# A change to a kernel

A Trainium2 kernel in raw Bass. Each change is traced through the code before it is run; then its result is given, and at the end why.

## The inputs

From the reference program:

~~~python
kernel_name = 'mk_gnn_resnorm_d2_gnn_r8_a703b8'
~~~

The reference program's inputs, by name, type and shape:

~~~text
x: float32 [6250, 160]
src: int32 [200000]
dst: int32 [200000]
edge_attr_16: float32 [200000, 16]
edge_attr_32: float32 [200000, 32]
edge_attr_4: float32 [200000, 4]
node_vec1: float32 [6250, 1]
L0_gnn_W1: float32 [64, 8, 64]
L0_gnn_W2: float32 [32, 8, 64]
L0_gnn_W3: float32 [64, 8, 32]
L0_gnn_W4: float32 [32, 8, 32]
L0_gnn_Wm: float32 [160, 160]
L0_gnn_bm: float32 [160]
L0_gnn_Wu: float32 [320, 160]
L0_gnn_bu: float32 [160]
L1_gnn_Wfc1: float32 [16, 64]
L1_gnn_Wfc2: float32 [64, 192]
L1_gnn_Wsc0: float32 [64, 64]
L1_gnn_Wsc1: float32 [32, 32]
L1_gnn_Wl1_0: float32 [64, 64]
L1_gnn_Wl1_1: float32 [32, 32]
L1_gnn_Wl2_s: float32 [96, 64]
L1_gnn_Wl2_v: float32 [96, 32]
L1_gnn_Wa: float32 [96, 1]
~~~

## The kernel

This version passes the check below. Parts that the changes do not touch are left out, as marked.

~~~python
import concourse.bass as bass
from concourse import mybir
from contextlib import ExitStack
import numpy as np
fp32 = mybir.dt.float32
bf16 = mybir.dt.bfloat16
i32 = mybir.dt.int32
ALU = mybir.AluOpType
ACT = mybir.ActivationFunctionType
AX = mybir.AxisListType
P = 128
N_NODES = 6250
# ... lines 13 to 41 left out
QUAD = 4
# ... lines 43 to 55 left out
        self.tiles = -(-N_EDGES // P)
# ... lines 57 to 64 left out
    def sb(n, s, d=fp32):
        return ctx.enter_context(nc.sbuf_tensor(f"{stage}{g.name}_{n}", s, d))
    def sem(n):
        return nc.alloc_semaphore(name=f"{stage}{g.name}_{n}")
# ... lines 69 to 74 left out
    row = P * g.tile_cols if g.by_tile else g.buckets
# ... lines 76 to 87 left out
        R.earlier = sb("earlier", [P, GROUPS, P], bf16)
# ... lines 89 to 92 left out
        R.ps_t, R.ps_eq, R.ps_g, R.ps_h, R.ps_s = banks
# ... lines 94 to 129 left out
        last = nc.vector.tensor_tensor(
            tile[:, par, :, :], R.digits[:, d, bass.ds(step * GROUPS, GROUPS)].unsqueeze(2).broadcast_to([P, GROUPS, size]),
            C["iota"][:, 0:size].unsqueeze(1).broadcast_to([P, GROUPS, size]), ALU.is_equal)
# ... lines 133 to 138 left out
        last = nc.tensor.matmul(R.ps_h[:, q, :, :], hi, lo, start=start and q == 0, stop=stop and q == Q - 1)
# ... lines 140 to 152 left out
        for par in range(2):
# ... lines 154 to 193 left out
        for par in range(2):
# ... lines 195 to 209 left out
        for par in range(2):
# ... lines 211 to 218 left out
        tiles = P * g.tile_cols
# ... lines 220 to 277 left out
        for par in range(2):
# ... lines 279 to 284 left out
        for par in range(2):
# ... lines 286 to 323 left out
        for par in range(2):
# ... lines 325 to 408 left out
def load_attributes(engine, S, parts, t, r, size=CHUNK):
    for dram, at in parts:
# ... lines 411 to 425 left out
        at = bass.ds(c * CHUNK, CHUNK)
# ... lines 427 to 442 left out
def load_rank_constants(nc, ctx, sem, A, ident, ident16, iota, first, stage=""):
    G0, G1 = A["groupings"]
    def sb(n, s, d=fp32):
        return ctx.enter_context(nc.sbuf_tensor(stage + n, s, d))
# ... lines 447 to 453 left out
    sums = {n: sb(n, [P, P]) for n in (() if first else ("all_groups", "groups_before", "digits_before"))}
# ... lines 455 to 458 left out
    consts += [(ident, A["ident"]), (iota, A["iota"])] if first else [(not_earlier32, A["not_earlier"]), (tile_end, A["tile_end"])]
# ... lines 460 to 474 left out
def gnn_kernel(nc, A, out, scratch):
    D0 = 160
    NS, NV = 64, 32
    VG = 4
# ... lines 479 to 486 left out
    rec0, rec1, f_tab, base_tab = scratch["rec0"], scratch["rec1"], scratch["f"], scratch["base"]
    outer = ExitStack()
    with outer:
# ... lines 490 to 495 left out
        sb = sb_in(outer)
# ... lines 497 to 500 left out
        ident = sb("ident", [P, P])
# ... lines 502 to 518 left out
        with nc.cleanup_on_exit(), ExitStack() as ctx:
            sb, ps = sb_in(ctx), ps_in(ctx)
            def sem(n):
                return nc.alloc_semaphore(name=n)
# ... lines 523 to 532 left out
            with ExitStack() as pro:
                sb, ps = sb_in(pro), ps_in(pro)
                FULL, REST = TILES // P, TILES % P
# ... lines 536 to 550 left out
                one = sb("one", [P, 1])
                all_ones = sb("all_ones", [P, P])
                before = sb("before", [P, P])
# ... lines 554 to 580 left out
                with nc.Block() as block:
# ... lines 582 to 721 left out
                    def _(act):
                        act.wait_ge(s_local_ps, 1)
                        nc.scalar.copy(loc[:, :], ps_x[:, :, :].rearrange("p a b -> p (a b)")[:, 0:TILES]).then_inc(s_local, 1)
                        for b in range(BLOCKS):
                            act.wait_ge(s_rel_ps, b + 1)
                            rows = P if b < FULL else REST
# ... lines 728 to 737 left out
                    def _(pe):
                        def rows_of(tile, b):
                            rows = P if b < FULL else REST
                            return tile[0:rows, b, :], rows
                        pe.wait_ge(s_bucket_t, 1)
                        for b in range(BLOCKS):
                            cols, rows = rows_of(bucket_t, b)
# ... lines 745 to 747 left out
                        for k in range(SRC_BUCKETS):
                            pe.wait_ge(s_in, k + 1)
                            for b in range(BLOCKS):
                                rows = P if b < FULL else REST
# ... lines 752 to 756 left out
                        for b in range(BLOCKS):
                            cols, rows = rows_of(local_t, b)
# ... lines 759 to 765 left out
                        for b in range(BLOCKS):
                            rows = P if b < FULL else REST
# ... lines 768 to 784 left out
            with ExitStack() as main:
# ... lines 786 to 805 left out
                ps_m = [ps(f"ps_m{b}", [P, 512]) for b in range(4)]
                ps_at = ps("ps_at", [P, 512])
                s_w, s_set = sem("w"), sem("set")
# ... lines 809 to 812 left out
                s_at, s_sel, s_xt_ps, s_y, s_ev = sem("at"), sem("sel"), sem("xt_ps"), sem("y"), sem("ev")
# ... lines 814 to 829 left out
                QB, QR = QUADS // P, QUADS % P
# ... lines 831 to 837 left out
                with nc.Block() as block:
# ... lines 839 to 1047 left out
                    def _(act):
# ... lines 1049 to 1115 left out
                        for c, table in enumerate((src_q, dst_q)):
                            for b in range(QB + 1):
                                rows = P if b < QB else QR
# ... lines 1119 to 1122 left out
                    def _(pe):
# ... lines 1124 to 1130 left out
                        def product(bank, at, rows, cols, source, weights):
                            return nc.tensor.matmul(bank[:, at:at + cols.stop - cols.start], source[rows, :], weights[rows, cols], start=True, stop=True,
                                                    tile_position=(rows.start, 0))
# ... lines 1134 to 1194 left out
                        for c in range(2):
                            flat = by_node[:, c, :, :].rearrange("p c w -> p (c w)")[:, 0:4 * QUAD_EDGES].rearrange("p (b e) -> p b e", e=QUAD_EDGES)
                            for b in range(QB + 1):
                                rows = P if b < QB else QR
# ... lines 1199 to 1210 left out
        with nc.cleanup_on_exit(), ExitStack() as ctx:
            sb, ps = sb_in(ctx), ps_in(ctx)
            def sem(n):
                return nc.alloc_semaphore(name=n)
# ... lines 1215 to 1225 left out
            with nc.Block() as block:
# ... lines 1227 to 1241 left out
                def _(act):
# ... lines 1243 to 1247 left out
                    def copy(w, r):
                        act.wait_ge(s_tp, w + 1)
                        nc.scalar.copy(acc_a[:, bass.ds(w * P, P)], ps_ta[r][:, 0:P]).then_inc(s_ta, 1)
# ... lines 1251 to 1257 left out
                def _(dve):
# ... lines 1259 to 1282 left out
                    def copy(w, r):
                        dve.wait_ge(s_tp, w + 1)
                        nc.vector.tensor_copy(acc_b[:, bass.ds(w * P, P)], ps_tb[r][0:NV + 1, 0:P]).then_inc(s_tb, 1)
# ... lines 1286 to 1289 left out
                def _(pe):
# ... lines 1291 to 1304 left out
                    def turn(w, r, first):
# ... lines 1306 to 1309 left out
                        nc.tensor.transpose(ps_tb[r][0:NV + 1, 0:P], acc[:, w, P:W1_], ident[:, :]).then_inc(s_tp, 1)
                    for w in range(NODE_TILES):
                        turn(w, w % 2, w < 2)
        with nc.cleanup_on_exit(), ExitStack() as ctx:
            sb, ps = sb_in(ctx, "any_"), ps_in(ctx, "any_")
            def sem(n):
                return nc.alloc_semaphore(name="any_" + n)
            C = load_rank_constants(nc, ctx, sem, A, ident, ident16, iota, False, "any_")
# ... lines 1318 to 1357 left out
        with nc.cleanup_on_exit(), ExitStack() as ctx:
            sb, ps = sb_in(ctx, "z_"), ps_in(ctx, "z_")
            def sem(n):
                return nc.alloc_semaphore(name="z_" + n)
            RING = 2 * GPB0
# ... lines 1363 to 1391 left out
            s_zero, s_w, s_prep, s_dve = (sem(n) for n in ("zero", "w", "prep", "dve"))
# ... lines 1393 to 1412 left out
            with nc.Block() as block:
                @block.sync
                def _(sp):
                    with sp.If(edges_out_of_order(sp) > 0):
# ... lines 1417 to 1424 left out
                        sp.wait_ge(s_zero, 5)
# ... lines 1426 to 1435 left out
                        for tile, dram in pieces:
                            sp.dma_start(tile, dram).then_inc(s_w, 16)
                        sp.dma_start(factor[:, :], A["factor0"]).then_inc(s_w, 16)
# ... lines 1439 to 1446 left out
                def _(pool):
                    with pool.If(edges_out_of_order(pool) > 0):
                        rounds = rounds_of(pool, 0)
                        for tile in (w_es, w_ex, w_ey, w_ez, w_nz):
                            nc.gpsimd.memset(tile[:], 0.0).then_inc(s_zero, 1)
# ... lines 1452 to 1465 left out
                def _(dve):
                    with dve.If(edges_out_of_order(dve) > 0):
# ... lines 1468 to 1520 left out
                        dve.wait_ge(s_w, 16 * 14)
# ... lines 1522 to 1540 left out
                def _(act):
                    with act.If(edges_out_of_order(act) > 0):
                        rounds = rounds_of(act, 0)
                        def evacuate(t, h, g):
# ... lines 1545 to 1549 left out
                            rows = slice(g * VG * 8, (g + 1) * VG * 8)
                            nc.scalar.copy(za[:, h, :, rows].rearrange("p b (v m) -> p b v m", v=VG), ps_a[:, g % 2, :, 0:8 * 24].rearrange("p v (m b) -> p b v m", b=24)).then_inc(s_za, 1)
                            nc.scalar.copy(zb[:, h, :, :, rows], ps_b[:, g % 2, 0:2 * P].rearrange("p (s r b) -> p s b r", s=2, b=4)).then_inc(s_zb, 1)
                        def copy_out(k):
                            act.wait_ge(s_win, k + 1)
                            act.wait_ge(s_o_ps, k + 3)
                            nc.scalar.copy(o_sb[:, 0:D0 + 1], ps_o[:, 0:D0 + 1]).then_inc(s_o, 1)
# ... lines 1557 to 1640 left out
        with ExitStack() as ctx:
# ... lines 1642 to 1669 left out
            ps_t = [ps(f"ps_t{r}", [P, 512]) for r in range(2)]
# ... lines 1671 to 1673 left out
            s_zero, s_scaled, s_wc_ps, s_wc = (sem(n) for n in ("zero", "scaled", "wc_ps", "wc"))
# ... lines 1675 to 1679 left out
            s_t, s_x1t = sem("t"), sem("x1t")
            s_f, s_fo, s_bo = sem("f"), sem("fo"), sem("bo")
            s_st = [sem(f"st{r}") for r in range(2)]
            s_w = sem("w")
            with nc.Block() as block:
                @block.sync
                def _(sp):
                    sp.wait_ge(s_zero, 2)
# ... lines 1688 to 1695 left out
                    for tile, dram in pieces:
                        sp.dma_start(tile, dram).then_inc(s_w, 16)
# ... lines 1698 to 1702 left out
                    def store(t, r):
# ... lines 1704 to 1706 left out
                        sp.dma_start(f_tab[at, :], f_out[:, r, :]).then_inc(s_st[r], 16)
# ... lines 1708 to 1726 left out
                def _(pool):
                    nc.gpsimd.memset(wn_a[:, :], 0.0).then_inc(s_zero, 1)
                    nc.gpsimd.memset(wn_b[:, :], 0.0).then_inc(s_zero, 1)
# ... lines 1730 to 1740 left out
                def _(dve):
                    nc.vector.memset(eps[:, :], 1e-5)
                    dve.wait_ge(s_w, WEIGHTS)
# ... lines 1744 to 1748 left out
                    def update(t, r):
# ... lines 1750 to 1757 left out
                        dve.wait_ge(s_w, WEIGHTS)
# ... lines 1759 to 1791 left out
                def _(act):
# ... lines 1793 to 1795 left out
                    def transposed(j, r):
                        act.wait_ge(s_t, j + 1)
                        nc.scalar.copy(x1t[:, r, :, :], ps_t[r][:, 0:2 * P].rearrange("p (a n) -> p a n", a=2)).then_inc(s_x1t, 1)
                    def products(t, r, first):
# ... lines 1800 to 1803 left out
                        nc.scalar.activation(f_out[:, r, :], ps_f[r][:, 0:D0], ACT.Copy, scale=vec[:, bass.ds(j, 1)]).then_inc(s_fo, 1)
# ... lines 1805 to 1824 left out
                def _(pe):
                    pe.wait_ge(s_w, WEIGHTS)
# ... lines 1827 to 1842 left out
                    def transposes(j, r, first):
# ... lines 1844 to 1846 left out
                        nc.tensor.transpose(ps_t[r][:, 0:P], x1[:, r, 0:P], ident[:, :])
                        nc.tensor.transpose(ps_t[r][:, P:2 * P], x1[:, r, NV:D0], ident[:, :]).then_inc(s_t, 1)
# ... lines 1849 to 1877 left out
        with ExitStack() as ctx:
            sb, ps, sem = sb_in(ctx, "q_"), ps_in(ctx, "q_"), sem_in(ctx, "q_")
            AHEAD, BATCH = 4, 2 * QUAD
            RING = 2 * AHEAD
            PAIRS = BATCH // 2
            BATCHES = TILES // BATCH
            ROUNDS = BATCHES // AHEAD
# ... lines 1885 to 1891 stand in the diff
            in_last = sb("in_last", [P, 1])
            tile_slot = sb("tile_slot", [1, NODES_OUT], i32)
            counted = sb("counted", [P, 3], bf16)
            zero = sb("zero", [P, 1])
            a16 = sb("a16", [P, AHEAD, 2, QUAD * 16])
            a4 = sb("a4", [P, AHEAD, 2, QUAD * 4])
            index = sb("index", [P, AHEAD, BATCH], i32)
# ... lines 1899 to 1905 stand in the diff
            full = sb("full", [P, 4, W1_])
            ta = sb("ta", [P, 4, 4, 32])
            tb = sb("tb", [P, 2, 4, 32])
# ... lines 1909 to 1911 left out
            stats = sb("stats", [P, 6])
            mean_var = sb("mean_var", [P, 2])
# ... lines 1914 to 1921 stand in the diff
            s_zero, s_w, s_prep, s_scaled, s_cnt, s_clean = (sem(n) for n in ("zero", "w", "prep", "scaled", "cnt", "clean"))
            s_a16 = [sem(f"a16_{h}") for h in range(AHEAD)]
# ... lines 1924 to 1935 stand in the diff
            with nc.Block() as block:
                @block.sync
                def _(sp):
                    of16 = A["edge_attr_16"].rearrange("p t w -> (p t) w").rearrange("(j p v) w -> p j (v w)", p=P, v=QUAD)
# ... lines 1940 to 1946 stand in the diff
                        reached(sp, s_oh, k - AHEAD + 1)
                        sp.dma_start(a4[:, h, :, :], of4[:, bass.ds(k * 2, 2), :]).then_inc(s_a4[h], 16)
                    def load_base(i):
                        reached(sp, s_y, i)
# ... lines 1951 to 1954 left out
                    for h in range(AHEAD):
                        load_scalars(0, h)
# ... lines 1957 to 1963 stand in the diff
                    sp.dma_start(tile_slot[:, :], A["tile_slot"]).then_inc(s_w, 16)
                    S_, V_, A_ = A["Wl2_s"], A["Wl2_v"], A["Wa"]
                    al = D0
                    pieces = [(wl2[0:64, C0, 0:64], S_[0:64, :]), (wl2[0:64, C0, al:al + 1], A_[0:64, :]),
# ... lines 1968 to 1971 left out
                              (wl2[MORE:MORE + NV, CB0, 128:160], V_[64:96, :]), (wl2[P - 1:P, CB0, al + 1:al + 2], A["ident"][0:1, 0:1]),
                              (wl2[MORE:MORE + NV, CBZ, 0:64], S_[64:96, :]), (wl2[MORE:MORE + NV, CBZ, al:al + 1], A_[64:96, :]),
                              (factor2[:, :], A["factor2"])]
                    for tile, dram in pieces:
                        sp.dma_start(tile, dram).then_inc(s_w, 16)
# ... lines 1977 to 1997 left out
                def _(pool):
                    def gather(t, i):
                        n = t * RING + i
                        reached(pool, s_msg, n - RING + 1)
                        if i % 2 == 0:
# ... lines 2003 to 2009 stand in the diff
                    with pool.Fori(1, ROUNDS) as t:
                        for i in range(RING):
# ... lines 2012 to 2018 stand in the diff
                    nc.vector.memset(counted[:, 2:3], 0.0).then_inc(s_prep, 1)
                    nc.vector.memset(zero[:, :], 0.0).then_inc(s_prep, 1)
                    nc.vector.memset(ps_m[:, :], 0.0).then_inc(s_clean, 1)
                    def onehots(t, h):
                        k = t * AHEAD + h
                        reached(dve, s_m, (k - AHEAD + 1) * 2)
# ... lines 2025 to 2029 left out
                        dve.wait_ge(s_hot, k + 1)
                        dve.wait_ge(s_a4[h], (t + 1) * 16)
# ... lines 2032 to 2037 stand in the diff
                        dve.wait_ge(s_fg[i], (t + 1) * (16 * QUAD))
                        dve.wait_ge(s_wt, k * 2 + g + 1)
                        w = ps_w[:, g, :, :, :].rearrange("p v b w -> p (v b) w")
                        at = slice(g * QUAD, (g + 1) * QUAD)
                        for part, c in enumerate((0, 64)):
                            nc.vector.tensor_tensor(prod[:, h % 2, at, part, 0:NS], w[:, :, c:c + NS], fg[:, i, :, 0:NS], ALU.mult)
                        for part, c in enumerate((128, 160)):
                            last = nc.vector.tensor_tensor(prod[:, h % 2, at, part, NS:D0].rearrange("p v (i u) -> p v i u", u=NV),
                                                           w[:, :, c:c + NV].unsqueeze(2).broadcast_to([P, QUAD, 3, NV]),
                                                           fg[:, i, :, NS:D0].rearrange("p v (i u) -> p v i u", u=NV), ALU.mult)
                        last.then_inc(s_msg, 1)
                    def add(j):
# ... lines 2050 to 2052 left out
                        for c in range(2):
                            reached(dve, s_add, j * 2 + c)
# ... lines 2055 to 2057 left out
                            nc.vector.scalar_tensor_tensor(at, ps_m[:, 0:W1_], split_q[:, c, bass.ds(j, 1)], at, ALU.mult, ALU.add).then_inc(s_add, 1)
# ... lines 2059 to 2064 left out
                    def finish(i):
# ... lines 2066 to 2078 left out
                        dve.wait_ge(s_w, WEIGHTS)
                        dve.wait_ge(s_bn, i + 1)
                        nc.vector.bn_aggr(mean_var[:, :], stats[:, :]).then_inc(s_var, 1)
                    def normalise(i):
                        dve.wait_ge(s_std, i + 1)
                        nc.vector.reciprocal(rstd[:, :], std[:, :]).then_inc(s_rstd, 1)
                        reached(dve, s_out, i * 16)
                        dve.wait_ge(s_rstd, i + 1)
                        nc.vector.tensor_scalar(x2[:, :], y[:, :], mean_var[:, 0:1], rstd[:, :], ALU.subtract, ALU.mult).then_inc(s_x2, 1)
                    def iteration(t, tile=None, before=None, last=False):
                        for h in range(AHEAD):
                            k = t * AHEAD + h
                            message(t, h, 0)
                            if not (isinstance(k, int) and k == 0):
                                add(k * 2 - 1)
                            message(t, h, 1)
# ... lines 2095 to 2106 stand in the diff
                    nc.vector.tensor_copy(counted[:, 1:2], in_last[:, :]).then_inc(s_cnt, 1)
                    dve.wait_ge(s_prep, 4)
                    iteration(0)
# ... lines 2110 to 2115 left out
                    normalise(ROUNDS - 3)
                    for i in (ROUNDS - 2, ROUNDS - 1):
                        finish(i)
# ... lines 2119 to 2132 stand in the diff
                            reached(act, s_fg[i], t * (16 * QUAD))
                        act.sem_inc(s_begun, 1)
                        nc.scalar.copy(index[:, h, :], src_q[:, bass.ds(k * 2, 2), :].rearrange("p j v -> p (j v)")).then_inc(s_index, 1)
                    def take(i, added):
                        slot = act.value_load(tile_slot[0:1, bass.ds(i, 1)], min_val=0, max_val=SLOTS_E - 4)
                        act.wait_ge(s_add, added)
                        reached(act, s_ft, i * 2)
                        act.sem_inc(s_begun, 1)
                        nc.scalar.copy(full[:, :, :], sums[:, bass.ds(slot, 4), :]).then_inc(s_full, 1)
                    def features(i, half):
                        reached(act, s_fo, i)
                        act.wait_ge(s_ft, i * 2 + half + 1)
                        for tile, at, c in ((ta, 0, 4), (tb, 256, 2)):
                            nc.scalar.copy(tile[:, :, 2 * half:2 * half + 2, :],
# ... lines 2147 to 2150 left out
                    def iteration(t, tile=None, before=None, last=False):
                        for h in range(AHEAD):
                            k = t * AHEAD + h
                            if tile is not None:
                                if h == 0:
                                    take(tile, t * (4 * AHEAD) - 4)
                                if h in (1, 2):
# ... lines 2158 to 2165 stand in the diff
                                deviation(before)
# ... lines 2167 to 2175 stand in the diff
                    with act.Fori(3, ROUNDS - 1) as t:
                        iteration(t, t - DONE_LAG, t - DONE_LAG - 1)
                    iteration(ROUNDS - 1, ROUNDS - 3, ROUNDS - 4, last=True)
                    deviation(ROUNDS - 3)
                    for i in (ROUNDS - 2, ROUNDS - 1):
                        take(i, 4 * BATCHES)
                        for half in range(2):
                            features(i, half)
# ... lines 2184 to 2199 stand in the diff
                        reached(pe, s_msg, (k - 1) * 2 + g + 1)
                        for b in range(2):
                            for half in range(2):
                                rows = slice(64 * half, 64 * half + 64)
                                last = nc.tensor.matmul(ps_w[:, g, half, b, 0:192], hidden[rows, par, 2 * g + b, :], wfc2[rows, :],
                                                        start=True, stop=True, tile_position=(64 * half, 0))
                        last.then_inc(s_wt, 1)
                    def node_sums(k, h, g, ones):
                        j = k * 2 + g
                        pe.wait_ge(s_oh, k + 1)
                        pe.wait_ge(s_msg, j + 1)
                        reached(pe, s_add, j * 2)
                        for v in range(QUAD):
# ... lines 2213 to 2219 stand in the diff
                                                    start=False, stop=(v == QUAD - 1), tile_position=(0, 96))
                        last.then_inc(s_m, 1)
                    def features(i, half):
# ... lines 2223 to 2225 left out
                        else:
                            reached(pe, s_y, i)
                        for q in range(2):
                            nc.tensor.transpose(ps_f[:, q * P:(q + 1) * P], full[:, 2 * half + q, 0:P], ident[:, :])
                            last = nc.tensor.matmul(ps_f[:, 256 + q * 64:320 + q * 64], full[64:P, 2 * half + q, W1_ - P:W1_], ident[64:P, 64:P],
                                                    start=True, stop=True, tile_position=(64, 0))
# ... lines 2232 to 2238 left out
                    def iteration(t, tile=None, last=False):
                        for h in range(AHEAD):
                            k, before = t * AHEAD + h, (h - 1) % AHEAD
                            first = isinstance(k, int) and k == 0
                            edge_weights(k, h % 2, 0)
# ... lines 2244 to 2252 stand in the diff
                            if tile is not None:
                                if h < 2:
                                    features(tile, h)
                                if h == 2:
                                    products(tile)
                    pe.wait_ge(s_w, WEIGHTS)
# ... lines 2259 to 2267 stand in the diff
                    with pe.Fori(3, ROUNDS - 1) as t:
                        iteration(t, t - DONE_LAG)
                    iteration(ROUNDS - 1, ROUNDS - 3, last=True)
# ... lines 2271 to 2277 left out
        with ExitStack() as ctx:
            sb, ps, sem = sb_in(ctx, "e_"), ps_in(ctx, "e_"), sem_in(ctx, "e_")
            AHEAD = 4
            RING = AHEAD * GPB1
            PAIRS = BATCH1 // 2
            wfc1 = sb("wfc1", [P, PAIRS, P])
# ... lines 2284 to 2286 left out
            same = sb("same", [P, G1.visits])
            rec = sb("rec", [P, AHEAD, BATCH1, REC1])
            fg = sb("fg", [P, RING, VG, D0])
# ... lines 2290 to 2293 left out
            scal_t = sb("scal_t", [P, P])
            hidden = sb("hidden", [P, 2, PAIRS, P])
            prod = sb("prod", [P, 2, BATCH1, 2, D0])
            run = sb("run", [P, 2, BATCH1, W1_])
            ones = sb("ones", [P, 1], bf16)
            ps_t = ps("ps_t", [P, 512])
            ps_h = ps("ps_h", [P, PAIRS, P])
            ps_w = ps("ps_w", [P, GPB1, 2, 2, 256])
            ps_m = ps("ps_m", [P, 2, 512])
            s_zero, s_w, s_prep, s_dve = (sem(n) for n in ("zero", "w", "prep", "dve"))
            s_rec = [sem(f"rec{i}") for i in range(AHEAD)]
            s_fg = [sem(f"fg{i}") for i in range(AHEAD)]
            LOADED = 16 * BATCH1
            s_oh = sem("oh")
            s_scal, s_t, s_scal_t, s_h, s_hid = (sem(n) for n in ("scal", "t", "scal_t", "h", "hid"))
            s_wt = sem("wt")
# ... lines 2310 to 2327 left out
            with nc.Block() as block:
                @block.sync
                def _(sp):
                    with sp.If(edges_out_of_order(sp) > 0):
                        rounds = rounds_of(sp, 1)
                        sp.wait_ge(s_zero, 1)
                        for v in range(BATCH1):
                            sp.dma_start(wfc1[16 * v:16 * v + 16, v // 4 * 2 + v % 2, v // 2 % 2 * 64:v // 2 % 2 * 64 + 64], A["Wfc1"]).then_inc(s_w, 16)
                        for v in range(2):
                            sp.dma_start(wfc2[64 * v:64 * v + 64, :], A["Wfc2"]).then_inc(s_w, 16)
# ... lines 2338 to 2347 left out
                def _(pool):
                    with pool.If(edges_out_of_order(pool) > 0):
                        rounds = rounds_of(pool, 1)
                        nc.gpsimd.memset(wfc1[:, :, :], 0.0).then_inc(s_zero, 1)
                        def group(t, i, first):
# ... lines 2353 to 2357 left out
                            for v in range(VG):
                                nc.gpsimd.indirect_dma_start(out=fg[:, i, v, :], out_offset=None, in_=f_tab,
# ... lines 2360 to 2367 left out
                def _(dve):
                    with dve.If(edges_out_of_order(dve) > 0):
# ... lines 2370 to 2378 left out
                        def onehots(t, h, first=False):
                            k = t * AHEAD + h
                            if not first:
                                dve.wait_ge(s_m, (k - AHEAD + 1) * PAIRS)
                            dve.wait_ge(s_rec[h], (t + 1) * LOADED)
                            rows = rec[:, h, :, :]
                            nc.vector.tensor_tensor(rel[:, h % 2, :], rows[:, :, REC1 - 1].bitcast(i32), first_node[:, bass.ds(k * BATCH1, BATCH1)], ALU.subtract).then_inc(s_dve, 1)
# ... lines 2386 to 2390 left out
                            nc.vector.tensor_tensor(onehot_sh[:, h, :, :, :], oh.unsqueeze(2).broadcast_to([P, BATCH1, 4, 32]),
                                                    rows[:, :, 16:20].unsqueeze(3).broadcast_to([P, BATCH1, 4, 32]), ALU.mult).then_inc(s_oh, 1)
                        def message(t, h, g, step, first):
                            i, k = h * GPB1 + g, t * AHEAD + h
                            if step == 0:
                                if g == 0 and not first:
                                    dve.wait_ge(s_m, (k - 1) * PAIRS)
                                dve.wait_ge(s_fg[h], (t + 1) * LOADED)
                                dve.wait_ge(s_wt, k * GPB1 + g + 1)
                            w = ps_w[:, g, :, :, :].rearrange("p v b w -> p (v b) w")
                            part, c = step % 2, (0, 64, 128, 160)[step]
                            to = prod[:, h % 2, g * VG:(g + 1) * VG, part, :]
                            if step < 2:
                                nc.vector.tensor_tensor(to[:, :, 0:NS], w[:, :, c:c + NS], fg[:, i, :, 0:NS], ALU.mult)
                            else:
                                last = nc.vector.tensor_tensor(to[:, :, NS:D0].rearrange("p v (i u) -> p v i u", u=NV),
                                                               w[:, :, c:c + NV].unsqueeze(2).broadcast_to([P, VG, 3, NV]),
                                                               fg[:, i, :, NS:D0].rearrange("p v (i u) -> p v i u", u=NV), ALU.mult)
                                if step == 3:
                                    last.then_inc(s_msg, 1)
                        def running(k, par, at, first=False):
                            if at == 0 and not first:
                                dve.wait_ge(s_st[par], (k - par) * (STORED // 2))
                            if at % 2 == 0:
                                dve.wait_ge(s_m, k * PAIRS + at // 2 + 1)
# ... lines 2416 to 2420 left out
                            nc.vector.scalar_tensor_tensor(run[:, par, at, :], before, same[:, bass.ds(no, 1)],
                                                           ps_m[:, at // 2 % 2, v * W1_:(v + 1) * W1_], ALU.mult, ALU.add).then_inc(s_run, 1)
# ... lines 2423 to 2450 left out
                def _(act):
                    with act.If(edges_out_of_order(act) > 0):
                        rounds = rounds_of(act, 1)
                        def copy_scalars(t, h, first=False):
                            act.wait_ge(s_rec[h], (t + 1) * LOADED)
                            if not first:
                                act.wait_ge(s_t, t * AHEAD + h)
                            nc.scalar.copy(scal[:, :, :], rec[:, h, :, 0:16]).then_inc(s_scal, 1)
                        def copy_transposed(k, first=False):
                            if not first:
                                act.wait_ge(s_h, k)
                            act.wait_ge(s_t, k + 1)
                            nc.scalar.copy(scal_t[:, :], ps_t[:, 0:P]).then_inc(s_scal_t, 1)
                        def silu(k, par, first=False):
                            if not first:
                                act.wait_ge(s_wt, (k - 1) * GPB1)
                            act.wait_ge(s_h, k + 1)
                            nc.scalar.activation(hidden[:, par, :, :], ps_h[:, :, :], ACT.Silu, scale=0.25).then_inc(s_hid, 1)
# ... lines 2469 to 2504 left out
                def _(pe):
                    with pe.If(edges_out_of_order(pe) > 0):
                        rounds = rounds_of(pe, 1)
                        pe.wait_ge(s_w, 160)
                        pe.wait_ge(s_prep, 5)
                        def transposed(k, first=False):
                            pe.wait_ge(s_scal, k + 1)
                            if not first:
                                pe.wait_ge(s_scal_t, k)
                            nc.tensor.transpose(ps_t[:, 0:P], scal[:, :, :].rearrange("p v a -> p (v a)"), ident[:, :]).then_inc(s_t, 1)
                        def hidden_layer(k, first=False):
                            if not first:
                                pe.wait_ge(s_hid, k)
                            pe.wait_ge(s_scal_t, k + 1)
                            for j in range(PAIRS):
                                last = nc.tensor.matmul(ps_h[:, j, :], wfc1[:, j, :], scal_t[:, :], start=(j == 0), stop=(j == PAIRS - 1))
                            last.then_inc(s_h, 1)
                        def edge_weights(k, par, g, first=False):
                            if g == 0:
                                pe.wait_ge(s_hid, k + 1)
                            if not first:
                                pe.wait_ge(s_msg, (k - 1) * GPB1 + g + 1)
                            for b in range(2):
                                for half in range(2):
                                    rows = slice(64 * half, 64 * half + 64)
                                    last = nc.tensor.matmul(ps_w[:, g, half, b, 0:192], hidden[rows, par, 2 * g + b, :], wfc2[rows, :],
                                                            start=True, stop=True, tile_position=(64 * half, 0))
                            last.then_inc(s_wt, 1)
                        def node_sums(k, h, j, first=False):
# ... lines 2534 to 2538 left out
                            if not first or j >= 2:
                                pe.wait_ge(s_run, (k * PAIRS + j - 1) * 2)
                            bank = ps_m[:, j % 2, :]
                            for v in range(2):
                                at = 2 * j + v
                                oh_sh = onehot_sh[:, h, at, :, :].rearrange("p c m -> p (c m)")
                                for c in range(4):
                                    strip = slice(32 * c, 32 * c + 32)
                                    nc.tensor.matmul(bank[strip, v * W1_:v * W1_ + D0], oh_sh[:, strip], prod[:, par, at, 1 if c < 3 else 0, :],
                                                     start=(v == 0), stop=False, tile_position=(0, 32 * c))
                            for v in range(2):
                                for c in range(4):
                                    strip = slice(32 * c, 32 * c + 32)
# ... lines 2552 to 2582 left out
        with ExitStack() as ctx:
# ... lines 2584 to 2608 left out
            s_zero, s_scaled, s_first, s_t, s_ta, s_o = (sem(n) for n in ("zero", "scaled", "first", "t", "ta", "o"))
            s_cur = [[sem(f"cur{h}_{r}") for r in range(AHEAD)] for h in range(2)]
            s_last = sem("last")
# ... lines 2612 to 2615 left out
            s_w = sem("w")
            MORE = P - NV - 1
            def load_sums(engine, half):
                def load(t, h, first):
                    i = t * AHEAD + h
                    if not first:
                        engine.wait_ge(s_t, i - AHEAD + 1)
# ... lines 2623 to 2633 left out
            with nc.Block() as block:
                @block.sync
                def _(sp):
                    with sp.If(edges_out_of_order(sp) > 0):
                        sp.dma_start(first_visit[:, :], scratch["tables1"]["vb"][0:BUCKETS + 1].rearrange("(o b) -> o b", o=1)).then_inc(s_first, 16)
                        sp.wait_ge(s_zero, 1)
# ... lines 2640 to 2649 left out
                        for tile, dram in pieces:
                            sp.dma_start(tile, dram).then_inc(s_w, 16)
                        load_sums(sp, 0)
                @block.gpsimd
                def _(pool):
                    with pool.If(edges_out_of_order(pool) > 0):
                        nc.gpsimd.memset(wl2[:, :, :], 0.0).then_inc(s_zero, 1)
                        load_sums(pool, 1)
                @block.vector
                def _(dve):
                    with dve.If(edges_out_of_order(dve) > 0):
# ... lines 2661 to 2664 left out
                        dve.wait_ge(s_w, WEIGHTS)
                        nc.vector.tensor_tensor(wl2[:, :, :], wl2[:, :, :], factor2[:, :].unsqueeze(2).broadcast_to([P, 6, OUT]), ALU.mult).then_inc(s_scaled, 1)
                        def finish(t, r, first):
# ... lines 2668 to 2682 left out
                            dve.wait_ge(s_w, WEIGHTS)
# ... lines 2684 to 2706 left out
                def _(act):
                    with act.If(edges_out_of_order(act) > 0):
                        def features(i, r, first):
                            if not first:
                                act.wait_ge(s_o, i - 1)
                            act.wait_ge(s_t, i + 1)
                            for dst_t, src_t in ((ta, ps_ta), (tb, ps_tb)):
                                nc.scalar.copy(dst_t[:, r, :, :, :], src_t[r][:, :].rearrange("p (q c n) -> p c q n", q=4, c=4)).then_inc(s_ta, 1)
# ... lines 2715 to 2744 left out
                def _(pe):
                    with pe.If(edges_out_of_order(pe) > 0):
                        pe.wait_ge(s_scaled, 1)
                        def transposes(t, h, first=False):
# ... lines 2749 to 2756 left out
                            last.then_inc(s_t, 1)
# ... lines 2758 to 2790 left out
    def pad(v, rows, value=0):
# ... lines 2792 to 2832 left out
    A, given = {"groupings": (G0, G1)}, {}
# ... lines 2834 to 2836 left out
        A[n] = nc.dram_tensor("in_" + n, v.shape, my.dt.from_np(v.dtype), kind="ExternalInput").ap()
# ... lines 2838 to 2842 left out
    S = {"rec0": scratch("rec0", (SLOTS, 34)), "rec1": scratch("rec1", (SLOTS, 22)), "f": scratch("f", (NODE_ROWS, 160)),
         "base": scratch("base", (NODE_ROWS, 160)), "sums": scratch("sums", (G1.visits, P, 161)), "tables0": tables(G0), "tables1": tables(G1)}
# ... lines 2845 to 2851 left out
~~~

## The check

Each version is built for the chip and then run in the instruction-level simulator with its race detector on. The run must end, and the outputs must be finite and agree with the reference within bounds. A version can fail by a data race, a semaphore race, a deadlock, NaN or inf, wrong values, a read of memory that it has not written, or a refusal by the build. The simulator fills memory that was never written with NaN and refuses most reads of bytes that still belong to an earlier tile.

## Change 1, to the kernel above

~~~diff
--- before.py
+++ after.py
@@ -1885,7 +1885,7 @@
             CX, CY, CZ, C0, CB0, CBZ = range(6)
             OUT = D0 + 2
             MORE = P - NV - 1
-            wfc1 = sb("wfc1", [P, PAIRS, P])
+            wfc1 = sb("wfc1", [P, P])
             wfc2 = sb("wfc2", [P, 192])
             wl2 = sb("wl2", [P, 6, OUT])
             factor2 = sb("factor2", [P, 6])
@@ -1899,7 +1899,7 @@
             fg = sb("fg", [P, RING, QUAD, D0])
             onehot = sb("onehot", [P, AHEAD, BATCH, 32], bf16)
             onehot_sh = sb("onehot_sh", [P, AHEAD, BATCH, 4, 32])
-            scal_t = sb("scal_t", [P, P])
+            scal_t = sb("scal_t", [P, 2, P])
             hidden = sb("hidden", [P, 2, PAIRS, P])
             prod = sb("prod", [P, 2, BATCH, 2, D0])
             sums = sb("sums", [P, SLOTS_E + 1, W1_])
@@ -1914,8 +1914,7 @@
             std = sb("std", [P, 1])
             rstd = sb("rstd", [P, 1])
             x2 = sb("x2", [P, D0])
-            ps_t = ps("ps_t", [P, 512])
-            ps_h = ps("ps_h", [P, PAIRS, P])
+            ps_h = ps("ps_h", [P, 4, 256])
             ps_w = ps("ps_w", [P, 2, 2, 2, 256])
             ps_m = ps("ps_m", [P, 512])
             ps_f = ps("ps_f", [P, 512])
@@ -1924,12 +1923,14 @@
             s_a4 = [sem(f"a4_{h}") for h in range(AHEAD)]
             s_fg = [sem(f"fg{i}") for i in range(RING)]
             s_index, s_hot, s_oh = sem("index"), sem("hot"), sem("oh")
-            s_t, s_scal_t, s_h, s_hid, s_wt = (sem(n) for n in ("t", "scal_t", "h", "hid", "wt"))
+            s_scal_t, s_h, s_hid, s_wt = (sem(n) for n in ("scal_t", "h", "hid", "wt"))
             s_msg, s_m, s_add = sem("msg"), sem("m"), sem("add")
             s_full, s_clear, s_ft, s_fc, s_fo = (sem(n) for n in ("full", "clear", "ft", "fc", "fo"))
             s_gate, s_y, s_bn, s_var, s_std, s_rstd, s_x2 = (sem(n) for n in ("gate", "y", "bn", "var", "std", "rstd", "x2"))
             s_base, s_out = sem("base"), sem("out")
             WEIGHTS = 16 * (10 + 15 + 3)
+            def place_of(v):
+                return v % 2 * 2 + v // 2
             def reached(engine, semaphore, value):
                 if not isinstance(value, int) or value > 0:
                     engine.wait_ge(semaphore, value)
@@ -1940,7 +1941,7 @@
                     of4 = A["edge_attr_4"].rearrange("p t w -> (p t) w").rearrange("(j p v) w -> p j (v w)", p=P, v=QUAD)
                     def load_scalars(t, h):
                         k = t * AHEAD + h
-                        reached(sp, s_t, k - AHEAD + 1)
+                        reached(sp, s_scal_t, k - AHEAD + 1)
                         sp.dma_start(a16[:, h, :, :], of16[:, bass.ds(k * 2, 2), :]).then_inc(s_a16[h], 16)
                     def load_harmonics(t, h):
                         k = t * AHEAD + h
@@ -1957,7 +1958,7 @@
                         load_harmonics(0, h)
                     sp.wait_ge(s_zero, 2)
                     for v in range(BATCH):
-                        sp.dma_start(wfc1[16 * v:16 * v + 16, v // 4 * 2 + v % 2, v // 2 % 2 * 64:v // 2 % 2 * 64 + 64], A["Wfc1"]).then_inc(s_w, 16)
+                        sp.dma_start(wfc1[16 * v:16 * v + 16, v % 2 * 64:v % 2 * 64 + 64], A["Wfc1"]).then_inc(s_w, 16)
                     for v in range(2):
                         sp.dma_start(wfc2[64 * v:64 * v + 64, :], A["Wfc2"]).then_inc(s_w, 16)
                     sp.dma_start(in_last[:, :], A["in_last"]).then_inc(s_w, 16)
@@ -2003,7 +2004,7 @@
                             pool.wait_ge(s_index, t * AHEAD + i // 2 + 1)
                         pool.sem_inc(s_begun, 1)
                         for v in range(QUAD):
-                            nc.gpsimd.indirect_dma_start(out=fg[:, i, v, :], out_offset=None, in_=f_tab,
+                            nc.gpsimd.indirect_dma_start(out=fg[:, i, place_of(v), :], out_offset=None, in_=f_tab,
                                                          in_offset=bass.IndirectOffsetOnAxis(ap=index[:, i // 2, i % 2 * QUAD + v:i % 2 * QUAD + v + 1], axis=0)).then_inc(s_fg[i], 16)
                     for i in range(RING):
                         gather(0, i)
@@ -2012,7 +2013,7 @@
                             gather(t, i)
                 @block.vector
                 def _(dve):
-                    nc.vector.memset(wfc1[:, :, :], 0.0).then_inc(s_zero, 1)
+                    nc.vector.memset(wfc1[:, :], 0.0).then_inc(s_zero, 1)
                     nc.vector.memset(wl2[:, :, :], 0.0).then_inc(s_zero, 1)
                     nc.vector.memset(sums[:, :, :], 0.0).then_inc(s_prep, 1)
                     nc.vector.memset(counted[:, 0:1], 1.0).then_inc(s_prep, 1)
@@ -2032,6 +2033,11 @@
                         nc.vector.tensor_tensor(onehot_sh[:, h, :, :, :], oh.unsqueeze(2).broadcast_to([P, BATCH, 4, 32]),
                                                 a4[:, h, :, :].rearrange("p g (v c) -> p (g v) c", c=4).unsqueeze(3).broadcast_to([P, BATCH, 4, 32]),
                                                 ALU.mult).then_inc(s_oh, 1)
+                    def scalars(t, h):
+                        k = t * AHEAD + h
+                        reached(dve, s_h, k - 1)
+                        dve.wait_ge(s_a16[h], (t + 1) * 16)
+                        nc.vector.transpose(scal_t[:, h % 2, :], a16[:, h, :, :].rearrange("p g w -> p (g w)")).then_inc(s_scal_t, 1)
                     def message(t, h, g):
                         i, k = h * 2 + g, t * AHEAD + h
                         reached(dve, s_m, (k - 2) * 2 + g + 1)
@@ -2095,12 +2101,16 @@
                             add(k * 2)
                             if not (last and h == AHEAD - 1):
                                 onehots(t + (h + 1) // AHEAD, (h + 1) % AHEAD)
+                            if not (last and h >= AHEAD - 2):
+                                scalars(t + (h + 2) // AHEAD, (h + 2) % AHEAD)
                             if h == 1 and tile is not None:
                                 clear(tile)
                             if h == 1 and before is not None:
                                 normalise(before)
                             if h == 3 and tile is not None:
                                 finish(tile)
+                    scalars(0, 0)
+                    scalars(0, 1)
                     onehots(0, 0)
                     dve.wait_ge(s_w, WEIGHTS)
                     nc.vector.tensor_tensor(wl2[:, :, :], wl2[:, :, :], factor2[:, :].unsqueeze(2).broadcast_to([P, 6, OUT]), ALU.mult).then_inc(s_scaled, 1)
@@ -2119,14 +2129,11 @@
                         normalise(i)
                 @block.scalar
                 def _(act):
-                    def transposed(k):
-                        reached(act, s_h, k)
-                        act.wait_ge(s_t, k + 1)
-                        nc.scalar.copy(scal_t[:, :], ps_t[:, 0:P]).then_inc(s_scal_t, 1)
                     def silu(k, par):
                         reached(act, s_wt, (k - 1) * 2)
                         act.wait_ge(s_h, k + 1)
-                        nc.scalar.activation(hidden[:, par, :, :], ps_h[:, :, :], ACT.Silu, scale=0.25).then_inc(s_hid, 1)
+                        nc.scalar.activation(hidden[:, par, :, :].rearrange("p b (a e) -> p b a e", a=4),
+                                             ps_h[:, :, 0:P].rearrange("p a (b e) -> p b a e", b=PAIRS), ACT.Silu, scale=0.25).then_inc(s_hid, 1)
                     def indices(t, h):
                         k = t * AHEAD + h
                         for i in (2 * h, 2 * h + 1):
@@ -2158,8 +2165,6 @@
                                     features(tile, h - 1)
                             if not last or h < AHEAD - 1:
                                 silu(k + 1, (h + 1) % 2)
-                            if not last or h < AHEAD - 2:
-                                transposed(k + 2)
                             if not last:
                                 indices(t + 1, h)
                             if h == 0 and before is not None:
@@ -2167,9 +2172,7 @@
                     for h in range(AHEAD):
                         indices(0, h)
                     act.wait_ge(s_w, WEIGHTS)
-                    transposed(0)
                     silu(0, 0)
-                    transposed(1)
                     iteration(0)
                     iteration(1)
                     iteration(2, 0)
@@ -2184,16 +2187,12 @@
                         deviation(i)
                 @block.tensor
                 def _(pe):
-                    def transposed(t, h):
-                        k = t * AHEAD + h
-                        pe.wait_ge(s_a16[h], (t + 1) * 16)
-                        reached(pe, s_scal_t, k)
-                        nc.tensor.transpose(ps_t[:, 0:P], a16[:, h, :, :].rearrange("p g w -> p (g w)"), ident[:, :]).then_inc(s_t, 1)
-                    def hidden_layer(k):
+                    def hidden_layer(k, par):
                         reached(pe, s_hid, k)
                         pe.wait_ge(s_scal_t, k + 1)
-                        for j in range(PAIRS):
-                            last = nc.tensor.matmul(ps_h[:, j, :], wfc1[:, j, :], scal_t[:, :], start=(j == 0), stop=(j == PAIRS - 1))
+                        for a in (0, 2, 1, 3):
+                            rows = slice(32 * a, 32 * a + 32)
+                            last = nc.tensor.matmul(ps_h[:, a, 0:P], wfc1[rows, :], scal_t[rows, par, :], start=True, stop=True, tile_position=(32 * a, 0))
                         last.then_inc(s_h, 1)
                     def edge_weights(k, par, g):
                         pe.wait_ge(s_hid, k + 1)
@@ -2213,7 +2212,7 @@
                             oh_sh = onehot_sh[:, h, g * QUAD + v, :, :].rearrange("p c m -> p (c m)")
                             for c in range(4):
                                 strip = slice(32 * c, 32 * c + 32)
-                                nc.tensor.matmul(ps_m[strip, 0:D0], oh_sh[:, strip], prod[:, h % 2, g * QUAD + v, 1 if c < 3 else 0, :],
+                                nc.tensor.matmul(ps_m[strip, 0:D0], oh_sh[:, strip], prod[:, h % 2, g * QUAD + place_of(v), 1 if c < 3 else 0, :],
                                                  start=(v == 0), stop=(c < 3 and v == QUAD - 1), tile_position=(0, 32 * c))
                         for v in range(QUAD):
                             last = nc.tensor.matmul(ps_m[96:P, D0:W1_], onehot[:, h, g * QUAD + v, :], counted[:, ones:ones + 1],
@@ -2244,9 +2243,7 @@
                             if not first:
                                 node_sums(k - 1, before, 0, 0)
                             if not last or h < AHEAD - 1:
-                                hidden_layer(k + 1)
-                            if not last or h < AHEAD - 2:
-                                transposed(t + (h + 2) // AHEAD, (h + 2) % AHEAD)
+                                hidden_layer(k + 1, (h + 1) % 2)
                             edge_weights(k, h % 2, 1)
                             if not first:
                                 node_sums(k - 1, before, 1, 0)
@@ -2259,9 +2256,7 @@
                     pe.wait_ge(s_scaled, 1)
                     pe.wait_ge(s_cnt, 1)
                     pe.wait_ge(s_clean, 1)
-                    transposed(0, 0)
-                    hidden_layer(0)
-                    transposed(0, 1)
+                    hidden_layer(0, 0)
                     iteration(0)
                     iteration(1)
                     iteration(2, 0)
~~~

### Trace

1. The hunks in order.
- `wfc1` shrinks to `[P, P]`, and `scal_t` becomes `[P, 2, P]`.
- `ps_t` is removed, and `ps_h` becomes `[P, 4, 256]` fp32.
- `s_t` is removed, and `place_of` maps 0,1,2,3 to 0,2,1,3.
- `load_scalars` waits on `s_scal_t` in place of `s_t`.
- The `Wfc1` copies land at rows `16v..16v+16`, columns `(v%2)*64..+64`.
- The gather writes `fg[:, i, place_of(v), :]`; the memset follows the new `wfc1` shape.
- A new DVE `scalars` transposes `a16[:, h]` into `scal_t[:, h % 2]` and increments `s_scal_t`; it is called two batches ahead and twice in the prologue.
- ACT loses `transposed`, and `silu` gets rearranged views of `ps_h` and `hidden`.
- PE loses `transposed`; `hidden_layer` becomes four matmuls at row tiles `(32a, 0)` in the order 0, 2, 1, 3.
- `node_sums` reads `prod` at `place_of(v)`.

2. PSUM space. `ps_h` is 4 × 256 × 4 = 4096 bytes, two banks. Before, `ps_t` (2048 bytes) and `ps_h` (4 × 128 × 4 = 2048 bytes) took two banks together. The bank count is unchanged. In SBUF `wfc1` loses 1536 bytes per partition and `scal_t` gains 512.

3. The data layout. The Trainium skill, "VectorE: DVE Perf Modes", states that the DVE transpose turns 32×32 blocks independently and writes SBUF; both operands here are SBUF fp32 `[128, 128]`. So `scal_t[32a+r, 32b+e] = a16[32a+e, 32b+r]`. Column block b of `a16` holds the 16 attributes of batch edges v = 2b and 2b+1.
 For row tile a, `wfc1[rows]` holds v' = 2a at local rows 0..15, columns 0..63, and v' = 2a+1 at local rows 16..31, columns 64..127, zeros elsewhere from the memset that `sp.wait_ge(s_zero, 2)` orders. The output is `ps_h[s*64+c, a, 32b+e]`, the hidden unit c of edge (partition 32a+e, v = 2b+s).
 `silu` writes `hidden[p, par, b, 32a+e]` from `ps_h[p, a, 32b+e]`, and reads only columns 0:128 of each a, which the four matmuls write. So `hidden[half*64+c, pair j]` belongs to v = 2j + half.

4. Does `place_of` match that? `edge_weights` writes `ps_w[:, g, half, b]` from pair `2g+b`, that is local edge 2b+half, at position 2·half+b of `(v b)`. For local v, half = v%2 and b = v//2, giving position `v % 2 * 2 + v // 2`, exactly `place_of(v)`. The gather puts edge v at that position in `fg`, `message` multiplies position by position, and `node_sums` reads `prod[..., g*QUAD + place_of(v)]` against `onehot_sh[..., g*QUAD + v]`. The values would agree.

5. `scal_t` writes against PE reads. `scalars(k)` overwrites half `h % 2`, last read by `hidden_layer(k-2)`. That call raises `s_h` to k−1, and `reached(dve, s_h, k - 1)` waits for it. For k=0 and 1 the value is −1 and 0, skipped, with nothing to guard; k=2 waits for 1; k=6 waits for 5. AHEAD = 4 is even, so `h % 2` equals the parity `(h + 1) % 2` that PE passes for k+1. `pe.wait_ge(s_scal_t, k + 1)` orders the read after the transpose, since `scalars` runs in order of k and each call adds 1.

6. `a16` reuse. Slot h is reloaded for batch k after `reached(sp, s_scal_t, k - AHEAD + 1)`. For k=4 the value 1 means `scalars(0)` has completed its read. `dve.wait_ge(s_a16[h], (t + 1) * 16)` replaces the wait that PE dropped: 16 for t=0, 32 for t=1.

7. The removed waits. ACT's `transposed` carried `s_h ≥ k` and `s_t ≥ k+1`, guarding `scal_t` and `ps_t`; step 5 covers the first, and `ps_t` is gone. PE's carried `s_a16` and `s_scal_t ≥ k`; step 6 covers the first, and the second guarded `ps_t`. `ps_h` stays guarded across engines by `reached(pe, s_hid, k)` and `act.wait_ge(s_h, k + 1)`.

8. A cycle? DVE step k runs messages, adds, `onehots(k+1)`, then `scalars(k+2)`, which needs `s_h ≥ k+1`, that is `hidden_layer(k)`, issued in PE step k−1. PE step k issues `hidden_layer(k+1)`, which needs `scalars(k+1)` from the end of DVE step k−1. Before that, DVE step k−1 ran `add(2(k-1))`, which by the count waits for `node_sums(k-1, g=0)`, and PE issues that in step k before `hidden_layer(k+1)`. Earlier in the step `message(k-1, 1)` needs `edge_weights(k-1, 1)` from PE step k−1. Nothing in DVE step k−1 before `scalars` needs `edge_weights(k, 1)` or later. The wait inside `add` is left out (lines 2050 to 2052). In the last round, `last and h >= AHEAD - 2` stops at batch 4·ROUNDS−1, the last that PE consumes.

9. The four new matmuls into `ps_h`. Each slice a starts at byte 1024·a within the tensor. With a bank-aligned start, a=0 (bytes 0..511) and a=1 (1024..1535) fall in the first bank; a=2 (2048..2559) and a=3 (3072..3583) fall in the second. Each output has M = 128 columns of `wfc1`, so every matmul writes all 128 partitions, all four quadrants. The row tiles are 0, 32, 64 and 96, all different, K = 32.
 Can two writes to one bank overlap? The issue order is a=0 (bank 0), 2 (bank 1), 1 (bank 0), 3 (bank 1), with no wait between them; only the last carries `then_inc(s_h, 1)`. The Trainium skill, "TensorE: Matmul & The Clock Gate", states that matmuls in distinct row groups run concurrently, starting about 4 ns apart, with four K=32 tiles spanning little more than one matmul's duration. They start and end in order, but the a=1 matmul starts while a=0 still streams its 128 columns. One matmul in between does not separate them.
 The Trainium skill, "PSUM — Partial Sum Buffer", states that different row tiles may not access one bank at once, that software must synchronise them, and that two such writes into one bank × quadrant raise the collision error at 4 or more fp32 columns. Here a=0 with a=1, and a=2 with a=3, are such pairs at 128 columns. By contrast, `ps_w[:, g, half]` is 2 × 256 × 4 = 2048 bytes, one bank per row tile. The repeated `start=True` clears only bits, which is harmless because nothing accumulates; the conflict remains.

10. Weighing. Layout, permutation, semaphore counts and space close in steps 2 to 8. The one fault is in step 9: row tiles 0 and 32 share the first bank of `ps_h`, row tiles 64 and 96 the second, with no semaphore between the writes. It occurs on every schedule, first at `hidden_layer(0, 0)` in the prologue. The forecast is a PSUM bank conflict reported as a data race; a pass would need the interleaved order to count as separation, and a refusal at build is the lesser alternative.

Verdict before the run: it fails with a data race (chance of passing: 30 in 100).

### Result

The version failed with a data race.

~~~text
PsumBankConflict: PSUM bank conflict (core 0): PE WRITE(q_ps_h) and the earlier PE WRITE(q_ps_h) both use PSUM bank 0, partitions 0-31, and nothing orders them: the earlier instruction is PE instruction #7301 and engine PE is only synchronized with PE instructions through #7300. PSUM collision: two Tensor Engine matmuls from different row tiles (stationary operands at SBUF partitions 0 and 32, tiling mode 32x128) write the same PSUM bank quadrant (partitions 0-127 and 0-127) without ordering. The PE array runs different row tiles of one tiling mode concurrently; on trn2 this is NRT error 1004 (PSUM_COLLISION) at 4 or more fp32 columns per matmul and silently wrong sums at 1-2 columns.
Prior Instruction I-15065 :  PE Matmult wait:S[q_scal_t]>=1 out=[dt.float32@q_ps_h_set:[[1024, 128], [1, 128]]] in=[dt.float32@q_scal_t_set:[[256, 32], [1, 128]], dt.float32@q_wfc1_set:[[128, 32], [1, 128]]] start_tensor_calc=True stop_tensor_calc=True tile_size=(32, 128) tile_position=(0, 0) 
Current Instruction I-15067 :  PE Matmult out=[dt.float32@q_ps_h_set+256:[[1024, 128], [1, 128]]] in=[dt.float32@q_scal_t_set+8192:[[256, 32], [1, 128]], dt.float32@q_wfc1_set+4096:[[128, 32], [1, 128]]] start_tensor_calc=True stop_tensor_calc=True tile_size=(32, 128) tile_position=(32, 0) 
~~~

## Trying a fix

Step 9 found this fault: the message's row tiles 0 and 32, instructions I-15065 and I-15067, are `a=0` and `a=1` in the first bank of `ps_h`. The second bank's `a=2` and `a=3` need the same ordering.

~~~diff
--- before.py
+++ after.py
@@ -1924,5 +1924,5 @@
             s_fg = [sem(f"fg{i}") for i in range(RING)]
             s_index, s_hot, s_oh = sem("index"), sem("hot"), sem("oh")
-            s_scal_t, s_h, s_hid, s_wt = (sem(n) for n in ("scal_t", "h", "hid", "wt"))
+            s_scal_t, s_half, s_h, s_hid, s_wt = (sem(n) for n in ("scal_t", "half", "h", "hid", "wt"))
             s_msg, s_m, s_add = sem("msg"), sem("m"), sem("add")
             s_full, s_clear, s_ft, s_fc, s_fo = (sem(n) for n in ("full", "clear", "ft", "fc", "fo"))
@@ -2193,5 +2193,9 @@
                         for a in (0, 2, 1, 3):
                             rows = slice(32 * a, 32 * a + 32)
+                            if a == 1:
+                                pe.wait_ge(s_half, k + 1)
                             last = nc.tensor.matmul(ps_h[:, a, 0:P], wfc1[rows, :], scal_t[rows, par, :], start=True, stop=True, tile_position=(32 * a, 0))
+                            if a == 2:
+                                last.then_inc(s_half, 1)
                         last.then_inc(s_h, 1)
                     def edge_weights(k, par, g):
~~~

The `a=2` matmul completes after `a=0`, so its increment of `s_half` covers both, and the wait before `a=1` holds back both later writes. Each pair left running together uses different banks. Batch k makes the (k+1)th increment, matching the wait, and that increment comes first in PE order, so no cycle forms. The semaphore replaces the removed `s_t`, and PSUM stays unchanged. The remaining risk is a hidden fault in the transpose or the rearranged views. Chance of passing: 85 in 100.

The patched version passed the check.

The run confirms that one wait on `s_half` orders the writes within each bank in the simulator; the patched version was not run on a chip. The patch cures the fault and keeps the change's layout, but gives up the overlap of all four row tiles: only two run together. `a=1` needs only `a=0`, yet also waits for `a=2`. No run tested the ordering of `a=2` and `a=3` alone.

## Why change 1 failed

The rule is the one that step 9 cites, as the message narrows it: different row tiles of one tiling mode may not write the same bank quadrant at once, and software must order them. At 128 columns a chip would likely raise error 1004 too (not run).

Before the change, the matmuls of `hidden_layer` read all 128 rows of `wfc1` and `scal_t`. They shared one row tile, so queue order was enough for the single bank of `ps_h`.

The trace in hindsight. Step 9 decided it. The message puts `a=0` and `a=1` in one bank, as the bank-aligned start that step 9 assumed would give, and the run settles the two doubts of step 10: the interleaved order does not separate the writes, and the build did not refuse. Step 8 rested on the left-out wait inside `add`; the patched version keeps those waits and ran to the end in the simulator. The second pair named in step 9, a=2 with a=3, is not reported; the same wait on `s_half` orders it in the patched version.

To carry over. When matmuls are split over row tiles with `tile_position`, compute the 2 KiB bank of each output and check that no two row tiles of one tiling mode write the same bank and quadrant without a semaphore wait or an explicit drain that orders one write after the other. Interleaving the issue order does not order them.
